# A change to a kernel

A Trainium2 kernel in raw Bass. Each change is traced through the code before it is run; then its result is given, and at the end why.

## The inputs

From the reference program:

~~~python
kernel_name = 'mk_hybrid_d2_jaxref_r8_86ac23'
~~~

The reference program's inputs, by name, type and shape:

~~~text
L0_attn_a_x: float32 [4, 512, 128]
L0_attn_a_Wq: float32 [1024, 128]
L0_attn_a_Wk: float32 [1024, 128]
L0_attn_a_Wv: float32 [1024, 128]
L0_attn_a_Wg: float32 [8, 128]
L0_attn_a_bg: float32 [8]
L0_attn_a_Wo: float32 [128, 1024]
L0_attn_a_qk_gain: float32 []
L0_attn_b_norm1_w: float32 [128]
L0_attn_b_norm2_w: float32 [128]
L0_attn_b_g_wq: float32 [128, 128]
L0_attn_b_g_kv_down: float32 [128, 32]
L0_attn_b_g_k_up: float32 [32, 32]
L0_attn_b_g_v_up: float32 [32, 32]
L0_attn_b_g_wo: float32 [128, 128]
L0_attn_b_l_wq: float32 [128, 128]
L0_attn_b_l_wk: float32 [128, 32]
L0_attn_b_l_wv: float32 [128, 32]
L0_attn_b_l_wo: float32 [128, 128]
L0_ffn_wqkv: float32 [2, 128, 1536]
L0_ffn_q_scale: float32 [2, 64]
L0_ffn_k_scale: float32 [2, 64]
L0_ffn_wo: float32 [2, 512, 128]
L0_ffn_ln_g: float32 [2, 128]
L0_ffn_ln_b: float32 [2, 128]
L0_ffn_w1: float32 [2, 128, 682]
L0_ffn_b1: float32 [2, 682]
L0_ffn_w2: float32 [2, 341, 128]
L0_ffn_b2: float32 [2, 128]
L1_attn_a_Wq: float32 [128, 128]
L1_attn_a_Wk: float32 [128, 128]
L1_attn_a_Wv: float32 [128, 128]
L1_attn_a_Wfc: float32 [128, 128]
L1_attn_b_ln_gamma: float32 [128]
L1_attn_b_ln_beta: float32 [128]
L1_attn_b_q_gamma: float32 [64]
L1_attn_b_k_gamma: float32 [64]
L1_attn_b_w_q: float32 [128, 128]
L1_attn_b_w_k: float32 [128, 128]
L1_attn_b_w_v: float32 [128, 128]
L1_attn_b_w_o: float32 [128, 128]
L1_attn_b_b_o: float32 [128]
L1_ffn_Ws: float32 [8, 128]
L1_ffn_bs: float32 [8]
L1_ffn_W1: float32 [8, 128, 128]
L1_ffn_b1: float32 [8, 128]
L1_ffn_W2: float32 [8, 128, 128]
L1_ffn_b2: float32 [8, 128]
~~~

## The kernel

This version passes the check below. Parts that the changes do not touch are left out, as marked.

~~~python
from contextlib import ExitStack
import numpy as np
import concourse.bass as bass
from concourse import mybir
STAGES = 8
ALU = mybir.AluOpType
ACT = mybir.ActivationFunctionType
F32 = mybir.dt.float32
U32 = mybir.dt.uint32
AX = mybir.AxisListType.X
P = 128
PAIR = 8
NP = 2
NB = 4
S = 512
NT = S // P
D = 128
HA, CH = 8, 64
HEADS = NB * HA
HF, DF = 8, 64
# ... lines 21 to 26 left out
NG, NR, HD = 4, 4, 8
HB = NG * NR
LW = 32
E = 8
TT = NB * NT
# ... lines 32 to 80 left out
WEIGHTS = [("a_qkv", 3072), ("a_wo", 1024), ("a_wg", 8),
# ... lines 82 to 85 left out
           ("c_qkv", 384), ("c_fc", 128),
# ... lines 87 to 89 left out
def program(nc, x_in, w_in, c_in, r_in, out, scratch, c_at):
# ... lines 91 to 93 left out
    with ExitStack() as ctx:
        def sb(name, shape, dt=F32):
            return ctx.enter_context(nc.sbuf_tensor(name, shape, dt))
        Wt, Ct, Rt = sb("weights", [P, w_cols]), sb("consts", [P, c_cols]), sb("rows", [P, r_cols])
        def W(name, a=0, b=None):
            at, w = w_at[name]
            return Wt[:, at + a:at + (w if b is None else b)]
# ... lines 101 to 107 left out
        ps = ctx.enter_context(nc.psum_tensor("ps", [P, 8, 512], F32))
# ... lines 109 to 111 left out
        X = sb("X", [P, TT, D])
        XB = sb("XB", [P, 2 * NT, D])
        Y = sb("Y", [P, TT, D])
        stats = sb("stats", [P, TT, 6])
        mv = sb("mv", [P, TT, 2])
        rstd = sb("rstd", [P, 80])
        xT = sb("xT", [P, S])
        tabs = sb("tabs", [P, 2, 4, NT * DF])
        arena = sb("arena", [P, 24576])
        taken = [0]
        def carve(n):
            at = taken[0]
            taken[0] += n
            assert taken[0] <= 24576, taken
            return arena[:, at:at + n]
# ... lines 127 to 137 left out
        small = sb("small", [P, 6, 16])
# ... lines 139 to 158 left out
        g_ss = sb("g_ss", [P, 2, 16])
        g_small = sb("g_small", [P, 4, 8])
        g_mn, g_ri, g_rs = g_small[:, 0, :], g_small[:, 1, :], g_small[:, 2:4, :]
        g_rstd = sb("g_rstd", [P, 2, NT])
# ... lines 163 to 174 left out
        b_p = carve(2 * 4 * 1280).rearrange("p (z g t) -> p z g t", z=2, g=NG)
        b_vx = carve(2 * NT * P).rearrange("p (k j g d) -> p k j g d", k=2, j=NT, g=NG)
        b_ri = sb("b_ri", [P, NR, NT, NG])
        b_ms, b_rs = sb("b_ms", [P, NT]), sb("b_rs", [P, 84])
        taken[0] = 0
        c_xT = carve(2 * 512).rearrange("p (z t) -> p z t", z=2)
        c_kv = carve(4 * 256).rearrange("p (z n) -> p z n", z=4)
        c_prod = carve(2 * 2048).rearrange("p (z d n) -> p z d n", z=2, d=HD)
        c_mix = carve(2 * 2048).rearrange("p (z n) -> p z n", z=2)
# ... lines 184 to 190 stand in the diff
        m_sq = carve(1024)
        m_qn, m_kn = (carve(512).rearrange("p (j d) -> p j d", j=NT) for _ in range(2))
        m_p = carve(2 * 1024).rearrange("p (z h s) -> p z h s", z=2, h=2)
        m_pT = carve(2 * 1024).rearrange("p (z h j t) -> p z h j t", z=2, h=2, j=NT)
        m_wv = carve(P)
        m_w = carve(2 * P).rearrange("p (h d) -> p h d", h=2)
        m_rs = sb("m_rs", [P, 2, 2])
        m_rn = sb("m_rn", [P, 16])
        taken[0] = 0
# ... lines 200 to 203 left out
        e_back = carve(2048).rearrange("p (i d) -> p i d", i=TT)
        e_ohT = carve(2048)
        e_small = carve(8 * 128).rearrange("p (k i e) -> p k i e", k=8, i=TT)
        e_lg, e_ex, e_pr, e_oh, e_cand, e_tot, e_pre, e_pos = (e_small[:, k] for k in range(8))
        e_m = carve(6 * 16).rearrange("p (k i) -> p k i", k=6)
        e_eo = carve(8)
        e_idx = sb("e_idx", [P, TT], U32)
        names = """lent0 lent1 lent2 lent3 ln_out pow_in pow_out dve_step act_step stage_end
            a_zero a_xT_ps a_xT a_gate_ps a_gate_in a_decay a_gsum a_gamma a_qk a_sq a_ss a_rn a_qn a_kn a_qt a_qT
# ... lines 213 to 219 stand in the diff
        sems = {n: ctx.enter_context(nc.semaphore(n)) for n in own}
        lent = [n for n in own if n[:2] == "a_" or n[:4] == "lent"]
        for stage in ("b_", "c_", "m_"):
            sems.update(zip([n for n in names if n[:2] == stage], [sems[n] for n in lent]))
        s = type("Sems", (), sems)
        batch_go = ctx.enter_context(nc.semaphore("batch_go"))
        batch_done = ctx.enter_context(nc.semaphore("batch_done"))
        batch_seen = ctx.enter_context(nc.semaphore("batch_seen"))
        s_loaded = ctx.enter_context(nc.semaphore("s_loaded"))
# ... lines 229 to 236 left out
        g_names = """zero ln var root4 yt hin pq pk sqq sqk rk rq ss ka qa root qt kt qin kin s ttr exp pt pin
            v vin vx0 vx1 vx2 vx3 pv os ot oin out add sh h2 hnt hnin gate gin val gelu mid b2 down y dve_step pool_step""".split()
        gs = type("GSems", (), {n: ctx.enter_context(nc.semaphore("g_" + n)) for n in g_names})
# ... lines 240 to 255 left out
        def need(eng, sem, n):
            if n > 0:
                eng.wait_ge(sem, n)
        @block.tensor
        def _(pe):
            mm, tr = pe.matmul, pe.transpose
# ... lines 262 to 265 left out
            def linear_attention():
                def turn_x(t):
                    z = (t + 4) // HA
                    pe.wait_ge(gs.ln, z + 1)
                    need(pe, s.a_yT, heads_by(t - 1))
                    for j in range(NT):
                        last = tr(ps[:, 6, j * P:(j + 1) * P], Y[:, NT * z + j, :], ident)
                    last.then_inc(s.a_xT_ps, 1)
                def gates(t):
# ... lines 275 to 277 left out
                    for j in range(NT):
                        last = mm(ps[:, 6, j * HA:(j + 1) * HA], a_xT[:, z % 2, j * P:(j + 1) * P], W("a_wg"),
                                  start=True, stop=True)
                    last.then_inc(s.a_gate_ps, 1)
                def decays(t):
# ... lines 283 to 286 left out
                    for i in range(NT - 1):
                        n, at = 2 * (NT - 1 - i), cross_at(i)
                        to = ps[:, 6, HA * at:HA * (at + n)].rearrange("p (n h) -> p n h", h=HA)
                        mm(to, C("cross"), log(i, n), start=i == 0, stop=True, skip_group_check=True)
                        for j in range(i + 1, NT):
                            k = 2 * (j - i) - 1
                            last = mm(to[:, k:k + 1], C("half0"), log(j, 1), start=False, stop=True,
                                      skip_group_check=True)
                            if j < NT - 1:
                                mm(to[:, k + 1:n], C("ones"), log(j, n - k - 1), start=False, stop=True,
                                   skip_group_check=True)
                    last.then_inc(s.a_gsum, 1)
                def project_qk(n):
# ... lines 300 to 302 left out
                    for c in range(2):
                        for j in range(NT):
                            last = mm(ps[:, c, j * P:(j + 1) * P], a_xT[:, z % 2, j * P:(j + 1) * P],
                                      W("a_qkv", 1024 * c + h * P, 1024 * c + (h + 1) * P), start=True, stop=True)
                    last.then_inc(s.a_qk, 1)
                def project_v(n):
                    z, h = n // HA, n % HA
                    need(pe, s.a_kT, n)
                    for j in range(NT):
                        last = mm(ps[:, 2, j * P:(j + 1) * P], a_xT[:, z % 2, j * P:(j + 1) * P],
                                  W("a_qkv", 2048 + h * P, 2048 + (h + 1) * P), start=True, stop=True)
# ... lines 314 to 326 left out
                def scores(n):
# ... lines 328 to 330 left out
                    for j in range(NT):
                        last = mm(ps[:, 3, j * P:(j + 1) * P], a_qT[:, n % 2, j * P:(j + 1) * P],
# ... lines 333 to 394 left out
            def windows(F):
# ... lines 396 to 481 left out
                def turn_y(g, t):
                    need(pe, gs.os, n0 + tiles_by(t - 2))
                    need(pe, gs.hin, m0 + g)
                    if g < NB:
                        pe.wait_ge(gs.ln, 2 * NB * F + NB + g + 1)
                    else:
                        pe.wait_ge(gs.y, m0 + g - NB + 1)
                    transposes(3, lambda j: Y[:, NT * (g % NB) + j, :]).then_inc(gs.yt, 1)
# ... lines 490 to 542 left out
            def small_heads():
                unit = lambda U: (U // NR, U % NR, U < 16)
                def prepare(k, i):
                    glob = k < NB
                    if i == 0:
                        if glob:
                            pe.wait_ge(gs.ln, 2 * NB + k + 1)
# ... lines 550 to 552 left out
                        transposes(4, lambda j: Y[:, NT * (k % NB) + j, :]).then_inc(s.b_xT_ps, 1)
                    elif i == 2 and glob:
                        pe.wait_ge(s.b_hT, k + 1)
                        need(pe, s.b_kT_in, k)
                        mm(ps[0:32, 5, :], W("b_down"), xT[:, :], start=True, stop=True).then_inc(s.b_lat_ps, 1)
                    elif i == 4:
# ... lines 559 to 562 left out
                        for j in range(NT):
                            t = slice(j * P, (j + 1) * P)
                            mm(ps[:, 4, t], xT[:, t], W("b_gq" if glob else "b_lq"), start=True, stop=True)
                        for j in range(NT):
                            t = slice(j * P, (j + 1) * P)
                            o = ps[:, 5, 64 * j:64 * j + 64]
                            if glob:
                                last = mm(o, b_latT[0:32, t], W("b_up")[0:32, :], start=True, stop=True)
                            else:
                                last = mm(o, xT[:, t], W("b_lkv"), start=True, stop=True)
                        last.then_inc(s.b_kvq, 1)
                    elif i == 12:
                        pe.wait_ge(s.b_rope, k + 1)
                        pe.wait_ge(s.b_qn, k + 1)
                        transposes(4, lambda j: b_qr[:, j, 0:HB, :].rearrange("p h d -> p (h d)"))
                        pe.wait_ge(s.b_kr, k + 1)
                        transposes(5, lambda j: b_kr[:, j].rearrange("p g r d -> p (g r d)")).then_inc(s.b_tps, 1)
                def scores(U, j, gp):
# ... lines 581 to 587 left out
                    for hh in range(2):
                        rows = slice(64 * gp + 32 * hh, 64 * gp + 32 * hh + 32)
                        last = mm(ps[:, 2 * (st % 2) + hh, 0:n], b_kT[rows, k % 2, r, j * P:(j + 1) * P],
                                  b_qT[rows, k % 2, j * P:j * P + n], start=True, stop=True)
                    last.then_inc(s.b_s, 1)
                def values(U, j):
# ... lines 594 to 599 left out
                    for g in range(NG):
                        rows = slice(32 * g, 32 * g + 32)
                        last = mm(ps[rows, 6 + U % 2, j * P:j * P + n], b_vx[:, k % 2, j, g, :],
# ... lines 603 to 605 left out
                def finish(U, j):
# ... lines 607 to 611 left out
                    if U % NR == 1 and 0 <= k < 2 * NB:
# ... lines 613 to 616 left out
                        elif j == 3:
                            pe.wait_ge(s.b_oT_in, k + 1)
                            for i in range(NT):
                                last = mm(ps[:, 7, i * P:(i + 1) * P], b_oT[:, i * P:(i + 1) * P],
                                          W("b_gwo" if k < NB else "b_lwo"), start=True, stop=True)
# ... lines 622 to 626 left out
                    for j in range(NT):
                        if U < 32:
                            scores(U, j, 0)
                            scores(U, j, 1)
                        finish(U, j)
                        if U < 28:
                            prepare(U // NR + 1, NR * (U % NR) + j)
                        if 1 <= U <= 32:
                            values(U - 1, j)
            def head_attention():
# ... lines 637 to 644 stand in the diff
                    need(pe, s.c_shift, u - 1)
                    for d in range(HD):
                        last = mm(ps[:, 2 + u % 2, 0:256], ident, c_prod[:, u % 2, d, :], start=d == 0, stop=d == HD - 1)
                    last.then_inc(s.c_s, 1)
                def turn_x(z):
                    pe.wait_ge(gs.ln, 4 * NB + z + 1)
                    need(pe, s.c_xT, z)
                    transposes(4, lambda j: Y[:, NT * z + j, :]).then_inc(s.c_xT_ps, 1)
                def rows_out(z):
                    pe.wait_ge(s.c_os, NT * z + NT)
                    need(pe, s.c_oT, z)
                    transposes(5, lambda j: c_os[:, z % 2, j, :]).then_inc(s.c_oT_ps, 1)
                    pe.wait_ge(s.c_oT, z + 1)
                    need(pe, s.c_add, z)
                    for j in range(NT):
                        last = mm(ps[:, 6, j * P:(j + 1) * P], c_oT[:, j * P:(j + 1) * P], W("c_fc"),
                                  start=True, stop=True)
                    last.then_inc(s.c_out, 1)
# ... lines 663 to 672 left out
            def full_attention():
                def fold_weights():
                    tr(ps[:, 7, 0:P], W("d_qkv", 2 * P, 3 * P), ident).then_inc(s.m_wv_ps, 1)
                    pe.wait_ge(s.m_wv, 1)
                    for h in range(2):
                        rows = slice(DF * h, DF * h + DF)
                        last = mm(ps[:, 5 + h, 0:P], m_wv[rows, :], W("d_wo")[rows, :], start=True, stop=True)
                    last.then_inc(s.m_w_ps, 1)
                def turn_x(z):
                    pe.wait_ge(gs.ln, 5 * NB + z + 1)
                    need(pe, s.m_vin, 2 * z)
                    transposes(7, lambda j: Y[:, NT * z + j, :]).then_inc(s.m_xT_ps, 1)
                def project_qk(z):
# ... lines 686 to 689 left out
                    for c in range(2):
                        for j in range(NT):
                            last = mm(ps[:, 5 + c, j * P:(j + 1) * P], m_xT[:, z % 2, j * P:(j + 1) * P],
                                      W("d_qkv", 128 * c, 128 * c + 128), start=True, stop=True)
                    last.then_inc(s.m_qk, 1)
                def project_v(z, h):
                    need(pe, s.m_vin, 2 * z + h)
                    for j in range(NT):
                        last = mm(ps[:, 7, j * P:(j + 1) * P], m_xT[:, z % 2, j * P:(j + 1) * P], m_w[:, h, :],
# ... lines 699 to 704 left out
                def scores(n):
# ... lines 706 to 709 left out
                    for h in range(2):
                        rows = slice(DF * h, DF * h + DF)
                        last = mm(ps[:, h, :], m_qT[rows, z % 2, i * P:(i + 1) * P], m_kT[rows, z % 2, :],
# ... lines 713 to 722 left out
                def values(n):
# ... lines 724 to 728 left out
                    for h in range(2):
                        for j in range(NT):
                            last = mm(ps[:, 4, h * P:(h + 1) * P], m_pT[:, n % 2, h, j, :], m_v[:, z % 2, h, j, :],
# ... lines 732 to 752 left out
            def experts(k):
# ... lines 754 to 767 left out
                mm(ps[:, 3, 128:256], C("ones"), oh, start=True, stop=True).then_inc(es.e_rank_ps, 1)
# ... lines 769 to 841 left out
        def _(act):
            steps_done = Count()
            after = chain(act, s.act_step, steps_done)
            copy = lambda o, i: act.activation(o, i, ACT.Copy)
            def linear_attention():
                def keep_x(t):
# ... lines 848 to 850 left out
                    copy(a_xT[:, z % 2, :], ps[:, 6, :]).then_inc(s.a_xT, 1)
                def log_gates(t):
# ... lines 853 to 856 left out
                    act.activation(g, g, ACT.Ln, bias=1.0).then_inc(s.a_decay, 1)
                def decays(t):
# ... lines 859 to 861 left out
                    act.activation(a_dec[:, z % 2], ps[:, 6, 0:96].rearrange("p (n h) -> p n h", h=HA), ACT.Exp,
                                   scale=-1.0).then_inc(s.a_gamma, 1)
                def exps(n):
                    c = 4 * (n % 2)
                    act.wait_ge(s.a_max, n + 1)
                    need(act, s.a_p, n)
                    for j in range(NT):
                        last = act.activation(a_e[:, j, :], a_sc[:, j, :], ACT.Exp, bias=nma[:, c + j:c + j + 1],
                                              scale=-1.0, accum_out=rsa[:, c + j:c + j + 1])
                    last.then_inc(s.a_exp, 1)
# ... lines 872 to 877 left out
                def keep_y(n):
                    act.wait_ge(s.a_y, n + 1)
                    need(act, s.a_wo, n - 1)
                    copy(a_yT[:, n % 2, :], ps[:, 6, :]).then_inc(s.a_yT, 1)
                def keep_q(n):
                    act.wait_ge(s.a_qt, n + 1)
                    need(act, s.a_st, n - 1)
                    copy(a_qT[:, n % 2, :], ps[:, 2, :]).then_inc(s.a_qT, 1)
                def keep_k(n):
                    act.wait_ge(s.a_kt, n + 1)
                    need(act, s.a_st, n - 1)
                    copy(a_kT[:, n % 2, :], ps[:, 2, :]).then_inc(s.a_kT, 1)
                def squares(n):
                    act.wait_ge(s.a_qk, n + 1)
                    need(act, s.a_ss, n)
                    act.activation(a_sq[:, :, 0:P], ps[:, 0:2, :].rearrange("p b (j d) -> p (b j) d", d=P), ACT.Square,
                                   scale=float(P) ** -0.5)\
                        .then_inc(s.a_sq, 1)
                def keep_probs(n):
                    act.wait_ge(s.a_pt, n + 1)
                    need(act, s.a_y, n - 1)
                    copy(a_mt[:, n % 2, :, 0:P], ps[:, 3, :].rearrange("p (j t) -> p j t", j=NT)).then_inc(s.a_pT, 1)
                def keep_values(n):
                    act.wait_ge(s.a_v, n + 1)
                    need(act, s.a_y, n - 3)
                    copy(a_v[:, n % 4], ps[:, 2, :].rearrange("p (j d) -> p j d", j=NT)).then_inc(s.a_vin, 1)
# ... lines 904 to 925 left out
            def windows(F):
# ... lines 927 to 934 left out
                def keep_values(n):
# ... lines 936 to 940 left out
                    copy(g_v[:, j, :], ps[:, 2, :]).then_inc(gs.vin, 1)
                def keep_qk(n):
# ... lines 943 to 945 left out
                    copy(g_qT, ps[:, 6, :].rearrange("p (c t) -> p c t", c=4)).then_inc(gs.qin, 1)
                    act.wait_ge(gs.kt, N + 1)
                    copy(g_kT[:, :, WIN + j * P:WIN + (j + 1) * P], ps[:, 7, :].rearrange("p (c t) -> p c t", c=4))\
                        .then_inc(gs.kin, 1)
                def keep_out(n):
# ... lines 951 to 953 left out
                    copy(g_oT, ps[:, 2, :].rearrange("p (c t) -> p c t", c=4)).then_inc(gs.oin, 1)
                def exps(n, hf):
                    N = n0 + n
                    act.wait_ge(gs.ttr, 2 * N + hf + 1)
                    need(act, gs.pt, 2 * N - 3 + hf)
                    for i in range(4):
                        h = 2 * i + hf
                        last = act.activation(g_p[:, n % 2, 4 * hf + i, :], g_sc[:, 4 * hf + i, :], ACT.Exp, scale=-1.0,
                                              bias=g_mn[:, h:h + 1], accum_out=g_rs[:, n % 2, h:h + 1])
                    last.then_inc(gs.exp, 1)
                def keep_probs(n, hf):
# ... lines 965 to 967 left out
                    copy(g_pT[:, 4 * hf:4 * hf + 4, :], ps[:, 6 + hf, :].rearrange("p (h t) -> p h t", h=4))\
                        .then_inc(gs.pin, 1)
                def keep_h(g):
                    act.wait_ge(gs.yt, m0 + g + 1)
                    need(act, gs.v, NT * (m0 + g - 1))
                    copy(g_hT[0:64, g % 2, :], ps[0:64, 3, :])
                    copy(g_hT[64:128, g % 2, 1:S], ps[64:128, 3, 0:S - 1]).then_inc(gs.hin, 1)
                def keep_hn(g):
# ... lines 976 to 978 left out
                    act.activation(g_hnT, ps[:, 5, :], ACT.Identity, scale=W("f_cols", 8 * l, 8 * l + 1),
                                   bias=W("f_cols", 8 * l + 1, 8 * l + 2)).then_inc(gs.hnin, 1)
                def keep_gate(g, c):
# ... lines 982 to 984 left out
                    bias = W("f_cols", 8 * l + 2 + c, 8 * l + 3 + c)
                    act.activation(g_gb[0:m, c, :], ps[0:m, 4 + c % 2, :], ACT.Identity, bias=bias[0:m, :])\
# ... lines 987 to 992 left out
                for t in range(-4, TILES + 9):
# ... lines 994 to 1004 left out
                    if live(t):
                        exps(t, 0)
# ... lines 1007 to 1011 left out
                    if live(t):
                        exps(t, 1)
# ... lines 1014 to 1017 left out
            def small_heads():
                def finish(U, j):
                    k = (U - 5) // NR
                    if U % NR == 1 and 0 <= k < 2 * NB and j == 2:
                        act.wait_ge(s.b_oT_ps, k + 1)
                        copy(b_oT, ps[:, 7, :]).then_inc(s.b_oT_in, 1)
                def prepare(k, i):
                    glob = k < NB
                    if i == 1:
                        act.wait_ge(s.b_xT_ps, k + 1)
                        act.activation(xT[:, :], ps[:, 4, :], ACT.Copy, scale=W("b_norm", 1 - glob, 2 - glob))\
                            .then_inc(s.b_hT, 1)
                    elif i == 3 and glob:
                        act.wait_ge(s.b_lat_ps, k + 1)
                        copy(b_latT[0:32, :], ps[0:32, 5, :]).then_inc(s.b_lat_in, 1)
                    elif i == 7:
                        act.wait_ge(s.b_ss, k + 1)
                        after(act.activation(b_rs[:, :], b_rs[:, :], ACT.Ln))
                        act.activation(b_rs[:, :], b_rs[:, :], ACT.Exp, scale=-0.5).then_inc(s.b_rn, 1)
                    elif i == 13:
                        act.wait_ge(s.b_tps, k + 1)
                        copy(b_qT[:, k % 2], ps[:, 4, :]).then_inc(s.b_qT_in, 1)
                for i in range(16):
                    prepare(0, i)
                for U in range(34):
                    k, glob = U // NR, U < 16
                    for j in range(NT):
                        if U < 32:
                            for gp in range(2):
                                st = 8 * U + 2 * j + gp
                                act.wait_ge(s.b_s, st + 1)
                                if j == 0 and gp == 0:
                                    need(act, s.b_pv, U - 1)
                                n, at, b = small_width(glob, j), small_at(glob, j), 2 * (st % 2)
                                act.activation(b_p[:, U % 2, 2 * gp:2 * gp + 2, at:at + n], ps[:, b:b + 2, 0:n],
                                               ACT.Exp, scale=float(HD) ** -0.5).then_inc(s.b_exp, 1)
                        finish(U, j)
# ... lines 1055 to 1060 stand in the diff
                    copy(c_kv[:, u % 4, :], ps[:, u % 2, 128:384]).then_inc(s.c_kv, 1)
# ... lines 1062 to 1070 stand in the diff
                    if 0 <= t + 1 < TT:
                        keep_kv(t + 1)
                    if t >= 6 and (t - 6) % NT == 0:
                        z = (t - 6) // NT
# ... lines 1075 to 1082 stand in the diff
                    act.wait_ge(s.m_xT_ps, z + 1)
                    need(act, s.m_v, 2 * z - 2)
                    act.activation(m_xT[:, z % 2, :], ps[:, 7, :], ACT.Identity, scale=W("d_cols", 0, 1),
                                   bias=W("d_cols", 1, 2)).then_inc(s.m_xT, 1)
                def squares(z):
                    act.wait_ge(s.m_qk, z + 1)
                    need(act, s.m_ss, z)
                    act.activation(m_sq.rearrange("p (b n) -> p b n", b=2), ps[:, 5:7, :], ACT.Square)\
                        .then_inc(s.m_sq, 1)
                def keep_values(z, h):
                    act.wait_ge(s.m_v, 2 * z + h + 1)
                    need(act, s.m_pv, NT * (z - 1))
                    copy(m_v[:, z % 2, h], ps[:, 7, :].rearrange("p (j d) -> p j d", j=NT)).then_inc(s.m_vin, 1)
                def keep_q(z):
                    act.wait_ge(s.m_tq, z + 1)
                    need(act, s.m_s, NT * (z - 1))
                    act.activation(m_qT[:, z % 2, :], ps[:, 5, :], ACT.Copy, scale=W("d_cols", 2, 3)).then_inc(s.m_qT, 1)
                def exps(n):
                    c = 2 * (n % 2)
                    act.wait_ge(s.m_max, n + 1)
                    need(act, s.m_tp, n - 1)
                    need(act, s.m_out, n - 1)
                    for h in range(2):
                        last = act.activation(m_p[:, n % 2, h, :], ps[:, h, :], ACT.Exp, bias=nma[:, c + h:c + h + 1],
                                              scale=scale, accum_out=m_rs[:, n % 2, h:h + 1])
                    last.then_inc(s.m_exp, 1)
                def keep_probs(n):
                    act.wait_ge(s.m_tp, n + 1)
                    need(act, s.m_pv, n - 1)
                    copy(m_pT[:, n % 2, 0], ps[:, 2, :].rearrange("p (j t) -> p j t", j=NT)).then_inc(s.m_pT_a, 1)
                act.wait_ge(s.m_wv_ps, 1)
                copy(m_wv, ps[:, 7, 0:P]).then_inc(s.m_wv, 1)
                act.wait_ge(s.m_w_ps, 1)
                copy(m_w, ps[:, 5:7, 0:P]).then_inc(s.m_w, 1)
                for t in range(-4, TT):
                    if rows_at(t):
                        exps(t)
# ... lines 1120 to 1132 left out
            def experts(k):
                for c in range(NB):
                    act.wait_ge(es.e_xT_ps, NB * k + c + 1)
                    copy(e_xT[:, c * 512:(c + 1) * 512], ps[:, c % 2, :]).then_inc(es.e_xT_in, 1)
                act.wait_ge(es.e_shift, k + 1)
                act.activation(e_ex, e_lg, ACT.Exp).then_inc(es.e_expd, 1)
                for c in range(NB):
                    act.wait_ge(es.e_xsT_ps, NB * k + c + 1)
                    copy(e_xT[:, c * 512:(c + 1) * 512], ps[:, c % 2, :]).then_inc(es.e_xsT_in, 1)
                act.wait_ge(es.e_oT_ps, k + 1)
                copy(e_ohT[0:E, :].rearrange("p (b n) -> p b n", b=4), ps[0:E, 4:8, :]).then_inc(es.e_oT_in, 1)
                act.wait_ge(es.e_b2_ps, k + 1)
                copy(e_acc.rearrange("p i d -> p (i d)").rearrange("p (b n) -> p b n", b=4), ps[:, 4:8, :])\
                    .then_inc(es.e_b2_in, 1)
                n = E * NB
                for q in range(n):
# ... lines 1149 to 1152 left out
                    act.activation(e_h[:, q % 2, :], ps[:, 4 + q % 2, :], ACT.Relu, bias=W("e_b1", e, e + 1))\
# ... lines 1154 to 1196 left out
        def _(dve):
            steps_done, asked, stepped, rooted = Count(), Count(), Count(), Count()
# ... lines 1199 to 1202 left out
            tt, ts, stt = dve.tensor_tensor, dve.tensor_scalar, dve.scalar_tensor_tensor
# ... lines 1204 to 1227 left out
            def norm_var(k, twice=False):
# ... lines 1229 to 1233 left out
                if twice:
                    ts(g_rstd[:, k, :], v, 1.0 + EPS5, EPS5 * EPS5, ALU.mult, ALU.add).then_inc(gs.var, 1)
                else:
                    ts(g_rstd[:, k, :], v, EPS5, None, ALU.add).then_inc(gs.var, 1)
                rooted.next()
            def norm_apply(k, dst, src, done):
                dve.wait_ge(gs.root4, rooted.n)
                for j in range(NT):
                    last = ts(dst[:, j, :], src[:, j, :], mv[:, NT * k + j, 0:1], g_rstd[:, k, j:j + 1],
                              ALU.subtract, ALU.mult)
                last.then_inc(done, 1)
            def linear_attention():
# ... lines 1246 to 1263 left out
                def normalise(n):
# ... lines 1265 to 1270 left out
                    tt(a_kn, view(1), wide(a_rn[:, n % 2, 4:8], [P, NT, P], 2), ALU.mult).then_inc(s.a_kn, 1)
# ... lines 1272 to 1287 left out
                def sums(n):
                    r = a_rn[:, n % 2, :]
                    if n == 0:
                        dve.wait_ge(s.a_zero, 1)
                    dve.wait_ge(s.a_sq, n + 1)
                    need(dve, s.a_kn, n - 1)
                    dve.tensor_reduce(r, a_sq, AX, ALU.add).then_inc(s.a_ss, 1)
# ... lines 1295 to 1330 left out
            def windows(F):
                n0, m0 = TILES * F, GROUPS * F
                heads = lambda t: t.rearrange("p (h d) -> p h d", h=HF)
                def norm_out(n):
                    N = n0 + n
                    dve.wait_ge(gs.pv, N + 1)
                    need(dve, gs.ot, N)
                    tt(heads(g_os), heads(ps[:, 3, :]), wide(g_ri, [P, HF, DF], 2), ALU.mult).then_inc(gs.os, 1)
# ... lines 1339 to 1349 left out
                def rope(src, low, tabs_at, l, j, done):
                    table = lambda i: wide(tabs[:, l, i, j * DF:(j + 1) * DF], [P, HF, DF], 1)
                    tt(heads(low[0]), heads(src), table(tabs_at), ALU.mult)
                    tt(heads(low[1]), heads(src), table(tabs_at + 1), ALU.mult).then_inc(done, 1)
# ... lines 1354 to 1361 left out
                def add_out(n):
                    i = n % TT
                    dve.wait_ge(gs.out, n0 + n + 1)
                    tt(Y[:, i, :], Y[:, i, :], ps[:, 2, 0:D], ALU.add).then_inc(gs.add, 1)
                def sums(n):
                    dve.wait_ge(gs.sqk, n0 + n + 1)
                    ss = g_ss[:, n % 2, :]
                    need(dve, gs.ttr, 2 * (n0 + n) - 2)
                    after(dve.tensor_reduce(ss, g_sqr.rearrange("p (h d) -> p h d", h=16), AX, ALU.add), True)
                    ts(ss, ss, 1e-24, None, ALU.max).then_inc(gs.ss, 1)
# ... lines 1372 to 1376 left out
                def mid(g, c):
# ... lines 1378 to 1381 left out
                    bias = W("f_cols", 8 * l + 5 + c, 8 * l + 6 + c)
# ... lines 1383 to 1390 left out
                for t in range(-4, TILES + 9):
# ... lines 1392 to 1426 left out
                    if live(t - 1):
                        dve.wait_ge(gs.dve_step, stepped.n)
                        norm_out(t - 1)
                dve.wait_ge(gs.y, m0 + GROUPS)
            def small_heads():
                flat = lambda a: a.rearrange("p j h d -> p (j h) d")
                stream = lambda k: Y[:, NT * (k % NB):NT * (k % NB) + NT, :]
                def fresh(z):
                    x = X[:, NT * z:NT * z + NT, :]
                    norm_stats(0, x)
                    norm_var(0)
                    norm_apply(0, stream(z), x, gs.ln)
                def prepare(k, i):
# ... lines 1440 to 1442 left out
                    if i == 0:
                        if glob:
                            dve.wait_ge(gs.ln, 2 * NB + k + 1)
# ... lines 1446 to 1448 left out
                        after(tt(b_sq[:, :, 0:D], y, y, ALU.mult))
                        need(dve, s.b_qn, k)
                        after(dve.tensor_reduce(b_rs[:, 80:84], b_sq[:, :, 0:D], AX, ALU.add))
                        after(ts(b_rs[:, 80:84], b_rs[:, 80:84], 1.0 / D, EPS6, ALU.mult, ALU.add))
                        after(ts(b_ms[:, :], b_rs[:, 80:84], EPS6, None, ALU.mult))
                    elif i == 5:
                        dve.wait_ge(s.b_kvq, k + 1)
                        dve.tensor_copy(b_qk[:, :, 0:HB, :], q.rearrange("p j (h d) -> p j h d", h=HB))
                        after(dve.tensor_copy(b_qk[:, :, HB:20, :], kv[:, :, 0:32].rearrange("p j (h d) -> p j h d", h=NG)))
                        after(tt(b_sq[:, :, :], b_qk.rearrange("p j h d -> p j (h d)"),
                                 b_qk.rearrange("p j h d -> p j (h d)"), ALU.mult))
                    elif i == 6:
# ... lines 1461 to 1463 left out
                        stt(ss, ss, 1.0 / HD, wide(b_ms[:, :], [P, NT, 20], 2), ALU.mult, ALU.add).then_inc(s.b_ss, 1)
                    elif i == 8:
# ... lines 1466 to 1469 left out
                        after(tt(flat(b_qk), flat(b_qk), wide(b_rs[:, 0:80], [P, 80, HD], 2), ALU.mult))
                        tt(b_vx[:, k % 2, :, :, 0:HD], kv[:, :, 32:64].rearrange("p j (h d) -> p j h d", h=NG),
                           b_rs[:, 80:84].unsqueeze(2).unsqueeze(3).broadcast_to([P, NT, NG, HD]), ALU.mult)\
                            .then_inc(s.b_qn, 1)
                    elif i == 9:
# ... lines 1475 to 1477 left out
                        tt(b_t[0], b_qk, cos, ALU.mult)
                        tt(b_t[1], b_qk, sin, ALU.mult).then_inc(s.b_rt, 1)
                    elif i == 11:
                        dve.wait_ge(s.b_rope, k + 1)
                        need(dve, s.b_tps, k)
                        for r in range(NR):
                            ins = dve.tensor_copy(b_kr[:, :, :, r, :], b_qr[:, :, HB:20, :])
                        ins.then_inc(s.b_kr, 1)
                    elif i == 13:
                        dve.wait_ge(s.b_tps, k + 1)
                        for r in range(NR):
                            ins = ts(b_kT[:, k % 2, r, :], ps[:, 5, :], C("rows", r, r + 1), None, ALU.mult)
                        ins.then_inc(s.b_kT_in, 1)
                def mask(U, j):
# ... lines 1492 to 1496 left out
                    tt(v, v, m.unsqueeze(1).broadcast_to([P, NG, n]), ALU.mult).then_inc(s.b_mask_v, 1)
                def finish(U, j):
# ... lines 1499 to 1503 left out
                    if j == 1 and 0 <= V < 32:
# ... lines 1505 to 1511 left out
                        tt(b_os[:, :, :, r, :], o[:, :, :, 0:HD], wide(b_ri[:, r], [P, NT, NG, HD], 3), ALU.mult)\
                            .then_inc(s.b_div, 1)
                    k = (U - 5) // NR
                    if U % NR == 1 and 0 <= k < 2 * NB and j == 3:
                        dve.wait_ge(s.b_out, k + 1)
                        to = stream(k) if k < NB else X[:, NT * (k - NB):NT * (k - NB) + NT, :]
# ... lines 1518 to 1524 left out
                        fresh(1)
                for U in range(34):
                    for j in range(NT):
                        finish(U, j)
                        if U < 32 and j % 2:
                            mask(U, j)
                        if U < 28:
                            prepare(U // NR + 1, NR * (U % NR) + j)
                        if j == 2 and U in (2, 6):
# ... lines 1534 to 1540 stand in the diff
                    need(dve, s.c_s, u - 1)
                    tt(c_prod[:, u % 2].rearrange("p d (h t) -> p d h t", h=HB),
                       heads(ps[:, u % 2, 0:128]).unsqueeze(3).broadcast_to(full),
                       heads(c_kv[:, u % 4, 0:128]).unsqueeze(2).broadcast_to(full), ALU.mult).then_inc(s.c_prod, 1)
                def shift(u):
                    dve.wait_ge(s.c_s, u + 1)
                    need(dve, s.c_mix, u - 1)
                    need(dve, s.c_sum, u - 1)
                    need(dve, s.c_shift, u)
                    sc = ps[:, 2 + u % 2, 0:256].rearrange("p (h t) -> p h t", h=HB)
                    after(dve.tensor_reduce(mxa[:, :], sc, AX, ALU.max))
                    tt(c_e[:, u % 2], sc, wide(mxa[:, :], [P, HB, HB], 2), ALU.subtract).then_inc(s.c_shift, 1)
                def sums(u):
                    r = c_sums[:, u % 2, :]
                    dve.wait_ge(s.c_exp, u + 1)
                    need(dve, s.c_os, u - 1)
                    after(dve.tensor_reduce(r, c_e[:, u % 2], AX, ALU.add))
                    dve.reciprocal(r, r).then_inc(s.c_sum, 1)
                def values(u):
                    z, j = u // NT, u % NT
                    dve.wait_ge(s.c_mix, u + 1)
                    dve.wait_ge(s.c_sum, u + 1)
                    need(dve, s.c_oT_ps, z - 1)
                    red = ps[:, 7, 0:P]
                    need(dve, s.c_os, u)
# ... lines 1566 to 1586 stand in the diff
                        dve.wait_ge(s.c_out, z + 1)
                        tt(x, x, ps[:, 6, :].rearrange("p (j d) -> p j d", j=NT), ALU.add).then_inc(s.c_add, 1)
                dve.wait_ge(s.c_add, NB)
            def full_attention():
                scale = float(DF) ** -0.5
                stream = lambda z: X[:, NT * z:NT * z + NT, :]
                def sums(z):
                    dve.wait_ge(s.m_sq, z + 1)
                    need(dve, s.m_norm, z)
                    after(dve.tensor_reduce(m_rn[:, :], m_sq.rearrange("p (n d) -> p n d", d=DF), AX, ALU.add))
                    ts(m_rn[:, :], m_rn[:, :], 1.0 / DF, 1e-16, ALU.mult, ALU.max).then_inc(s.m_ss, 1)
                def normalise(z):
                    dve.wait_ge(s.m_rn, z + 1)
                    need(dve, s.m_tk, z)
                    for c, dst in enumerate((m_qn, m_kn)):
                        src = ps[:, 5 + c, :].rearrange("p (n d) -> p n d", d=DF)
                        ins = tt(dst.rearrange("p j (h d) -> p (j h) d", d=DF), src,
                                 wide(m_rn[:, 8 * c:8 * c + 8], [P, 8, DF], 2), ALU.mult)
                    ins.then_inc(s.m_norm, 1)
                def keep_k(z):
                    dve.wait_ge(s.m_tk, z + 1)
                    need(dve, s.m_s, NT * (z - 1))
                    ts(m_kT[:, z % 2, :], ps[:, 6, :], W("d_cols", 3, 4), None, ALU.mult).then_inc(s.m_kT, 1)
                def maxima(n):
# ... lines 1611 to 1614 left out
                    ts(nma[:, c:c + 2], mxa[:, c:c + 2], -scale, None, ALU.mult).then_inc(s.m_max, 1)
# ... lines 1616 to 1620 left out
                def add_rows(n):
                    x, r = X[:, n, :], m_rs[:, n % 2, :]
# ... lines 1623 to 1625 left out
                    stt(x, ps[:, 4, 0:P], r[:, 0:1], x, ALU.mult, ALU.add).then_inc(s.m_half, 1)
                    dve.wait_ge(s.m_half, n + 1)
                    stt(x, ps[:, 4, P:2 * P], r[:, 1:2], x, ALU.mult, ALU.add).then_inc(s.m_out, 1)
                for t in range(-6, TT + 1):
# ... lines 1630 to 1635 left out
                    if z < NB and r == 1:
                        norm_apply(0, Y[:, NT * z:NT * z + NT, :], stream(z), gs.ln)
                    z, r = (t + 4) // NT, (t + 4) % NT
                    if 0 <= z < NB and r == 2:
                        sums(z)
# ... lines 1641 to 1649 left out
            def experts(k):
# ... lines 1651 to 1654 left out
                layer_norm(X, e_xl, TT, EPS5).then_inc(es.e_ln, 1)
# ... lines 1656 to 1662 left out
                step(tt(e_pr, e_ex, three(e_m[:, 2]), ALU.mult))
                step(dve.tensor_reduce(e_m[:, 3], e_pr, AX, ALU.max))
                step(tt(e_cand, e_pr, three(e_m[:, 3]), ALU.is_equal))
                step(tt(e_cand, e_cand, wide(C("iota8"), [P, TT, E], 1), ALU.mult))
                step(dve.tensor_reduce(e_m[:, 4], e_cand, AX, ALU.min))
                tt(e_oh, wide(C("iota8"), [P, TT, E], 1), three(e_m[:, 4]), ALU.is_equal)
                tt(e_xl, e_xl, e_m[:, 3].unsqueeze(2).broadcast_to([P, TT, D]), ALU.mult).then_inc(es.e_probs, 1)
# ... lines 1670 to 1681 left out
                step(tt(e_pos, e_pos, e_oh, ALU.mult))
# ... lines 1683 to 1686 left out
                for q in range(n):
# ... lines 1688 to 1691 left out
                    for j in range(NT):
                        i = NT * c + j
                        ins = stt(e_acc[:, i, :], ps[:, 6 + q % 2, j * P:(j + 1) * P], e_oh[:, i, e:e + 1],
                                  e_acc[:, i, :], ALU.mult, ALU.add)
                    ins.then_inc(es.e_acc_in, 1)
                dve.wait_ge(es.e_back_in, 16 * (k + 1))
                tt(X[:, :, :], X[:, :, :], e_back, ALU.add).then_inc(es.e_out, 1)
# ... lines 1699 to 1744 left out
        def _(pool):
            asked, stepped, rooted = Count(), Count(), Count()
# ... lines 1747 to 1753 left out
            def linear_attention():
                def root4():
                    pool.wait_ge(gs.var, rooted.next())
                    pool.tensor_tensor(g_rstd[:, 0, :], g_rstd[:, 0, :], C("neghalf", 0, NT), ALU.pow)\
                        .then_inc(gs.root4, 1)
# ... lines 1759 to 1779 left out
                for t in range(-6, HEADS):
# ... lines 1781 to 1784 left out
                    if begins(t, -6):
                        root4()
                        pool.wait_ge(gs.root4, rooted.n)
            def small_heads():
# ... lines 1789 to 1792 left out
                def root4():
                    pool.wait_ge(gs.var, rooted.next())
                    pool.tensor_tensor(g_rstd[:, 0, :], g_rstd[:, 0, :], C("neghalf", 0, NT), ALU.pow)\
                        .then_inc(gs.root4, 1)
                def prepare(k, i):
# ... lines 1798 to 1803 left out
                    elif i == 2 and k > NB:
                        z = k - NB - 1
                        pool.wait_ge(s.b_add, z + 1)
                        x = X[:, NT * z:NT * z + NT, :]
                        pool.tensor_tensor(x, x, Y[:, NT * z:NT * z + NT, :], ALU.add).then_inc(s.b_xy, 1)
                root4()
                for i in range(16):
                    if i == 7:
                        root4()
                    prepare(0, i)
                for U in range(34):
                    glob = U < 16
                    for j in range(NT):
                        if U < 32 and j % 2 == 0:
# ... lines 1818 to 1821 left out
                            pool.tensor_tensor(v, v, m.unsqueeze(1).broadcast_to([P, NG, n]), ALU.mult)\
# ... lines 1823 to 1825 left out
                        if j == 2 and U in (2, 6):
                            root4()
            def windows(F):
                n0, m0 = TILES * F, GROUPS * F
                halves = lambda t: t.rearrange("p (h a d) -> p h a d", h=HF, a=2)
                heads = lambda t: t.rearrange("p (h d) -> p h d", h=HF)
                def root4(k):
                    pool.wait_ge(gs.var, rooted.next())
                    pool.tensor_tensor(g_rstd[:, k, :], g_rstd[:, k, :], C("neghalf", 0, NT), ALU.pow)\
                        .then_inc(gs.root4, 1)
# ... lines 1836 to 1844 left out
                def roots(n):
# ... lines 1846 to 1849 left out
                    pool.tensor_tensor(heads(g_kr), heads(g_kr),
                                       ss[:, 8:16].unsqueeze(2).broadcast_to([P, HF, DF]), ALU.mult).then_inc(gs.ka, 1)
                    pool.tensor_tensor(ss[:, 0:8], ss[:, 0:8], C("neghalf", 0, 8), ALU.pow).then_inc(gs.root, 1)
                def add_bias(g):
# ... lines 1854 to 1856 left out
                    x, y = X[:, NT * z:NT * z + NT, :], Y[:, NT * z:NT * z + NT, :]
# ... lines 1858 to 1868 left out
                for t in range(-4, TILES + 9):
                    if at_step(t, -4) and t < 12:
                        root4(0)
                    if at_step(t, 7):
                        root4(1)
                    if live(t + 2):
                        turn_pairs(t + 2)
                        roots(t + 2)
                    if at_step(t, 8):
                        add_bias((t - 8) // 4)
            def head_attention():
                def mix(u):
                    pool.wait_ge(s.c_exp, u + 1)
                    need(pool, s.c_os, u - 1)
                    full = [P, HB, HD, HB]
                    vals = c_kv[:, u % 4, 128:256].rearrange("p (t d) -> p d t", t=HB)
# ... lines 1885 to 1892 stand in the diff
                        pool.wait_ge(gs.var, rooted.next())
                        pool.tensor_tensor(g_rstd[:, 0, :], g_rstd[:, 0, :], C("neghalf", 0, NT), ALU.pow)\
                            .then_inc(gs.root4, 1)
            def full_attention():
                for t in range(-6, TT):
                    z, r = (t + 6) // NT, (t + 6) % NT
                    if z < NB and r == 0:
                        pool.wait_ge(gs.var, rooted.next())
                        pool.tensor_tensor(g_rstd[:, 0, :], g_rstd[:, 0, :], C("neghalf", 0, NT), ALU.pow)\
                            .then_inc(gs.root4, 1)
                    if z < NB and r == 2:
                        x = X[:, NT * z:NT * z + NT, :]
                        pool.wait_ge(gs.ln, 5 * NB + z + 1)
# ... lines 1906 to 1957 left out
        def _(sp):
            sp.dma_start(X[:, :, :], x_in.rearrange("b (t p) d -> p (b t) d", p=P)).then_inc(s_x, 16)
# ... lines 1960 to 1971 left out
            def windows(F):
# ... lines 1973 to 1980 left out
                def shift(g):
                    z = NT * (g % NB)
                    sp.wait_ge(gs.add, n0 + NT * g + NT)
                    need(sp, gs.h2, m0 + g)
                    sp.dma_start(g_h[:, :, 0:64], Y[:, z:z + NT, 0:64]).then_inc(gs.sh, 16)
                    sp.dma_start(g_h[1:P, :, 64:128], Y[0:P - 1, z:z + NT, 64:128]).then_inc(gs.sh, 16)
                    sp.dma_start(g_h[0:1, 1:NT, 64:128], Y[P - 1:P, z:z + NT - 1, 64:128]).then_inc(gs.sh, 16)
                sp.wait_ge(gs.zero, F + 1)
                for t in range(-4, TILES + 9):
                    if at_step(t, 5):
                        shift((t - 5) // 4)
# ... lines 1992 to 2023 left out
            sp.dma_start(out.rearrange("b (t p) d -> p (b t) d", p=P), X[:, :, :]).then_inc(s_store, 16)
# ... lines 2025 to 2118 left out
~~~

## The check

Each version is built for the chip and then run in the instruction-level simulator with its race detector on. The run must end, and the outputs must be finite and agree with the reference within bounds. A version can fail by a data race, a semaphore race, a deadlock, NaN or inf, wrong values, a read of memory that it has not written, or a refusal by the build. The simulator fills memory that was never written with NaN and refuses most reads of bytes that still belong to an earlier tile. The race detector takes semaphore waits and drains, with what follows from them, as order. Queue order serves between TensorE's matmuls and transposes, except in the row-tile case below; on another engine it does not order a compute instruction's write after an earlier compute instruction's read, whatever the distance. It also counts as data races, when nothing orders them, two engines on one PSUM bank and 32-partition quadrant, reads included; two matmuls from different row tiles of one tiling mode into one bank and quadrant; and two Pool instructions in which different Q7 cores both read or both write the same 16 partitions, the cores being counted from each operand's start partition. A wait on an engine's compute instruction covers its earlier compute instructions. Most reads of SBUF or PSUM bytes last written under another tensor's name are refused, padding included.

## Change 1, to the kernel above

~~~diff
--- before.py
+++ after.py
@@ -184,7 +184,9 @@
         c_e = carve(2 * 256).rearrange("p (z h t) -> p z h t", z=2, h=HB)
         c_os = carve(2 * 512).rearrange("p (z j n) -> p z j n", z=2, j=NT)
         c_oT = carve(512)
+        c_w = carve(384)
         c_sums = sb("c_sums", [P, 2, HB])
+        c_nm = sb("c_nm", [P, NT])
         taken[0] = 0
         m_xT, m_qT, m_kT = (carve(2 * 512).rearrange("p (z t) -> p z t", z=2) for _ in range(3))
         m_v = carve(2 * 1024).rearrange("p (z h j d) -> p z h j d", z=2, h=2, j=NT)
@@ -213,7 +215,7 @@
             a_kt a_kT a_s a_st a_max a_exp a_raw a_sum a_p a_pt a_pT a_cross a_y a_yT a_wo a_add a_v a_vin
             b_zero b_xT_ps b_hT b_lat_ps b_lat_in b_kvq b_ss b_rn b_qn b_rt b_rope b_kr b_tps b_qT_in b_kT_in
             b_s b_exp b_mask_p b_mask_v b_pv b_o_in b_rT b_div b_oT_ps b_oT_in b_out b_add b_xy
-            c_xT_ps c_xT c_qkv c_kv c_prod c_s c_shift c_exp c_sum c_mix c_os c_oT_ps c_oT c_out c_add
+            c_w c_nm c_xT_ps c_xT c_qkv c_kv c_prod c_s c_shift c_exp c_sum c_mix c_os c_oT_ps c_oT c_out c_add
             m_wv_ps m_wv m_w_ps m_w m_xT_ps m_xT m_qk m_sq m_ss m_rn m_norm m_tq m_qT m_tk m_kT m_v m_vin m_xb
             m_s m_max m_exp m_tp m_pT_a m_pT_b m_pv m_half m_out""".split()
         own = [n for n in names if n[:2] not in ("b_", "c_", "m_")]
@@ -637,8 +639,9 @@
                 def project(u):
                     z, j = u // NT, u % NT
                     pe.wait_ge(s.c_xT, z + 1)
+                    pe.wait_ge(s.c_w, 1)
                     need(pe, s.c_prod, u - 1)
-                    mm(ps[:, u % 2, 0:384], c_xT[:, z % 2, j * P:(j + 1) * P], W("c_qkv"), start=True, stop=True)\
+                    mm(ps[:, u % 2, 0:384], c_xT[:, z % 2, j * P:(j + 1) * P], c_w, start=True, stop=True)\
                         .then_inc(s.c_qkv, 1)
                 def sum_products(u):
                     pe.wait_ge(s.c_prod, u + 1)
@@ -1055,6 +1058,12 @@
                         if U < 28:
                             prepare(k + 1, NR * (U % NR) + j)
             def head_attention():
+                def norm_out(z):
+                    act.wait_ge(s.c_nm, z + 1)
+                    for j in range(NT):
+                        last = act.activation(Y[:, NT * z + j, :], X[:, NT * z + j, :], ACT.Identity,
+                                              scale=g_rstd[:, 0, j:j + 1], bias=c_nm[:, j:j + 1])
+                    last.then_inc(gs.ln, 1)
                 def keep_kv(u):
                     act.wait_ge(s.c_qkv, u + 1)
                     need(act, s.c_mix, u - 3)
@@ -1062,9 +1071,15 @@
                 def exps(u):
                     act.wait_ge(s.c_shift, u + 1)
                     act.activation(c_e[:, u % 2], c_e[:, u % 2], ACT.Exp, scale=float(HD) ** -0.5).then_inc(s.c_exp, 1)
-                for t in range(-3, TT + 3):
+                copy(c_w[:, 0:256].rearrange("p (b d h) -> p b d h", b=2, h=HB),
+                     W("c_qkv", 0, 256).rearrange("p (b h d) -> p b d h", b=2, h=HB))
+                copy(c_w[:, 256:384], W("c_qkv", 256, 384)).then_inc(s.c_w, 1)
+                for t in range(-5, TT + 3):
+                    z = (t + 5) // NT
+                    if (t + 5) % NT == 0 and z < NB:
+                        norm_out(z)
                     z = (t + 3) // NT
-                    if (t + 3) % NT == 0 and z < NB:
+                    if (t + 3) % NT == 0 and 0 <= z < NB:
                         act.wait_ge(s.c_xT_ps, z + 1)
                         need(act, s.c_qkv, NT * (z - 1))
                         copy(c_xT[:, z % 2, :], ps[:, 4, :]).then_inc(s.c_xT, 1)
@@ -1075,8 +1090,8 @@
                         act.wait_ge(s.c_oT_ps, z + 1)
                         need(act, s.c_out, z)
                         copy(c_oT, ps[:, 5, :]).then_inc(s.c_oT, 1)
-                    if 0 <= t < TT:
-                        exps(t)
+                    if 0 <= t - 1 < TT:
+                        exps(t - 1)
             def full_attention():
                 scale = float(DF) ** -0.5
                 def keep_x(z):
@@ -1534,7 +1549,7 @@
                             fresh(U // 4 + 2)
                 dve.wait_ge(s.b_add, 2 * NB)
             def head_attention():
-                heads = lambda ap: ap.rearrange("p (h d) -> p d h", h=HB)
+                heads = lambda ap: ap.rearrange("p (d h) -> p d h", h=HB)
                 full = [P, HD, HB, HB]
                 def products(u):
                     dve.wait_ge(s.c_kv, u + 1)
@@ -1566,21 +1581,23 @@
                     after(dve.tensor_reduce(red, c_mix[:, u % 2].rearrange("p (n t) -> p n t", t=HB), AX, ALU.add))
                     tt(c_os[:, z % 2, j, :].rearrange("p (h d) -> p h d", h=HB), red.rearrange("p (h d) -> p h d", h=HB),
                        wide(c_sums[:, u % 2, :], [P, HB, HD], 2), ALU.mult).then_inc(s.c_os, 1)
-                for t in range(-5, TT + 4):
+                for t in range(-6, TT + 4):
                     if 0 <= t < TT:
                         products(t)
                     if 0 <= t - 1 < TT:
-                        sums(t - 1)
+                        shift(t - 1)
                     if 0 <= t - 2 < TT:
                         values(t - 2)
-                    if 0 <= t < TT:
-                        shift(t)
-                    z, r = (t + 5) // NT, (t + 5) % NT
+                    if 0 <= t - 1 < TT:
+                        sums(t - 1)
+                    z, r = (t + 6) // NT, (t + 6) % NT
                     if z < NB and r == 0:
                         norm_stats(0, X[:, NT * z:NT * z + NT, :])
                         norm_var(0)
                     if z < NB and r == 1:
-                        norm_apply(0, Y[:, NT * z:NT * z + NT, :], X[:, NT * z:NT * z + NT, :], gs.ln)
+                        dve.wait_ge(gs.root4, rooted.n)
+                        need(dve, gs.ln, 4 * NB + z)
+                        stt(c_nm[:, :], mv[:, 0:NT, 0], -1.0, g_rstd[:, 0, :], ALU.mult, ALU.mult).then_inc(s.c_nm, 1)
                     if t >= 7 and (t - 7) % NT == 0:
                         z = (t - 7) // NT
                         x = X[:, NT * z:NT * z + NT, :]
@@ -1885,8 +1902,8 @@
                     pool.tensor_tensor(c_mix[:, u % 2].rearrange("p (h d t) -> p h d t", h=HB, t=HB),
                                        c_e[:, u % 2].unsqueeze(2).broadcast_to(full),
                                        vals.unsqueeze(1).broadcast_to(full), ALU.mult).then_inc(s.c_mix, 1)
-                for t in range(-5, TT + 1):
-                    z, r = (t + 5) // NT, (t + 5) % NT
+                for t in range(-6, TT + 1):
+                    z, r = (t + 6) // NT, (t + 6) % NT
                     if 0 <= t - 1 < TT:
                         mix(t - 1)
                     if z < NB and r == 0:
~~~

### Trace

1. The diff, hunk by hunk.
- Carves `c_w` (384 floats of arena) and adds `c_nm` [P, 4] in SBUF.
- Adds semaphore names `c_w` and `c_nm` ahead of the other `c_` names.
- `project` waits `s.c_w` and takes `c_w` as moving operand (banks 0 and 1).
- ScalarE gets `norm_out(z)`: reads X, `g_rstd[:, 0]`, `c_nm`; writes Y; increments `gs.ln`.
- ScalarE copies the weights into `c_w`, its loop starts at -5, and exps lag by one (`exps(t - 1)`).
- `heads` on VectorE reads (d h).
- VectorE's loop starts at -6, the order becomes products(t), shift(t-1), values(t-2), sums(t-1); `norm_apply` gives way to an `stt` into `c_nm`.
- The Pool loop starts at -6.

2. Do the new names fit? There are now 17 `c_` names, zipped with lent0..lent3 and the `a_` names, of which far more exist. The `c_` names only move to other physical semaphores. Clearing between stages lies in left-out lines; the reuse of one semaphore by all stages already depends on it.

3. Is `c_w` laid out for its readers? In: (b h d) with b=2, h=16, d=8, 256 columns, viewed p b d h. Out: (b d h), the same [P, 2, 8, 16]. Columns 256:384 stay (h d). So q and k leave the matmul as (d h), which `"p (d h) -> p d h"` reads; v keeps the order `mix` reads with `"p (t d) -> p d t"`. The second copy increments `s.c_w`, and a wait on it covers the first copy. `pe.wait_ge(s.c_w, 1)` stands before the matmul. This agrees.

4. Space and operands. The arena's printed c carves are 1024+1024+4096+4096+512+1024+512+384 = 12672 of 24576. Scale and bias of the new activation are [P, 1] SBUF operands, which ScalarE accepts. `c_nm` = -mean*rstd, so rstd*x + c_nm is the former value.

5. `gs.ln` counts. TensorE waits 16+z+1 in this stage, and ScalarE makes the four increments 17..20. VectorE made the earlier ones in other stages, whose boundary code is not printed. Within this stage there is one incrementer only.

6. Who reads `g_rstd[:, 0, :]`, and is it free for rewriting? Before the change VectorE itself read it in `norm_apply`. Now ScalarE does: `scale=g_rstd[:, 0, j:j + 1]`. VectorE by hand:
- t=-6: (z=0, r=0) `norm_stats`, `norm_var(0)` writes `g_rstd[:, 0]`. Pool raises it in place.
- t=-5: (z=0, r=1) waits root4, needs `gs.ln` 16, writes `c_nm`, increments `s.c_nm` to 1.
- t=-4, -3: nothing.
- t=-2: (z=1, r=0) `norm_stats`, then `norm_var(0)`, whose `ts(g_rstd[:, k, :], v, EPS5, ...)` writes the same four columns.
- t=-1: (z=1, r=1) `need(dve, gs.ln, 4 * NB + z)` = 17.

7. Is the write at t=-2 ordered after `norm_out(0)`? That call starts only on `s.c_nm` 1 and makes four activations, then raises `gs.ln` to 17. VectorE first asks for 17 at t=-1, one trip after the write. That line protects `c_nm`, not `g_rstd`. No products, shift or values run at negative t, so no other printed VectorE wait reaches ScalarE. The Pool path does not help: root4 waits `gs.var`, not ScalarE, and its in-place pow at t=-2 is a second unguarded write. The start of `norm_var` and the body of `norm_stats` are left out; the verdict here rests on the printed caller and body lines. The engines are independent processors joined only by semaphores, as the Trainium skill's architecture page states. A read by ScalarE and writes by VectorE and Pool therefore stand unordered.

8. The later groups: norm_var for z=2 is at t=2. There VectorE has met `c_kv` in products(0), and `keep_kv(0)` follows `norm_out(1)` on ScalarE (both in its t=-1 trip), so the read is covered. For z=3 at t=6 the same path through `c_kv` covers `norm_out(2)`. Only the first reuse is open.

9. Can the new order stall? ScalarE at t=3: (3+5)=8, z=2, so `norm_out(2)` comes first and waits `s.c_nm` >= 3. Only at the end of that trip does it issue `exps(2)`. VectorE raises `s.c_nm` to 3 at its t=3 ((3+6)=9, z=2, r=1), near the end of the body. Before that it runs products(3), shift(2), values(1) and then `sums(t - 1)` = sums(2), which waits `c_exp` >= 3.

10. `c_exp` reaches 3 only with `exps(2)`, behind `norm_out(2)` in the ScalarE queue. At t=2 ScalarE issued `exps(1)`, giving 2. So ScalarE waits for `c_nm` 3, VectorE for `c_exp` 3: a closed cycle in trip t=3. At z=1 (t=-1) VectorE has no sums, so the cycle does not arise there. It would stop the run on any schedule that gets that far.

11. Other order changes. values(t-2) waits `c_sum` t-1, supplied by sums(t-2) one trip earlier. shift(t-1) waits `c_s` t, and TensorE's sum of t-1 needs `c_prod` t and `c_shift` t-2. `c_e` reuse is held by `need(dve, s.c_mix, u - 1)` and the `c_sum` need. `c_kv` has four slots with `c_mix` u-3. These hold; the TensorE loop itself is not printed.

12. Weighing. Two faults stand: the unordered rewrite of `g_rstd[:, 0]` at VectorE t=-2 against `norm_out(0)`, and the cycle at t=3. The rewrite comes five trips earlier, before any product is formed, and lacks an ordering wait on every schedule that the printed lines allow. With the detector on during the run, the forecast is that the data race is reported first; the deadlock is what would remain if a left-out line closed it, or if races were reported only after the run ends.

Verdict before the run: it fails with a data race (chance of passing: 2 in 100).

### Result

The version failed with a data race.

~~~text
RaceCondition: Single-core race (core 0)
WRITE(g_rstd) without proper synchronization with prior op READ(g_rstd) which is Activation instruction #1823, but this WRITE is only synchronized with Activation instructions through #1820.
Prior Instruction I-16254 : ACT Activation wait:S[lent1]>=1 out=[dt.float32@Y_set:[[2048, 128], [1, 128]]] in=[dt.float32@X_set:[[2048, 128], [1, 128]], dt.float32@c_nm_set:[[4, 128], [1, 1]], dt.float32@g_rstd_set:[[8, 128], [1, 1]], 0] func=ActivationFunctionType.Identity 
Current Instruction I-21380 : DVE TensorScalarPtr wait:S[g_dve_step]>=196 out=[dt.float32@g_rstd_set:[[8, 128], [1, 4]]] in=[dt.float32@mv_set+1:[[32, 128], [2, 4]], 0.00001] op0=AluOpType.add reverse0=False op1=AluOpType.bypass reverse1=False apply_transpose=False is_tensor_scalar_addr=False is_scalar_tensor_tensor=False is_tensor_tensor_scan=False negate_second_output=False  update:S[g_var]++1
~~~

## Trying a fix

Steps 6 and 7 found this: ScalarE #1823 is the last read in `norm_out(0)`, while VectorE's `add` 0.00001 write, `norm_var(0)` for z=1, is ordered only through #1820. The `gs.ln` wait must precede that write. Steps 9 and 10's cycle needs `norm_out` after `exps`.

~~~diff
--- before.py
+++ after.py
@@ -1076,7 +1076,4 @@
                 copy(c_w[:, 256:384], W("c_qkv", 256, 384)).then_inc(s.c_w, 1)
                 for t in range(-5, TT + 3):
-                    z = (t + 5) // NT
-                    if (t + 5) % NT == 0 and z < NB:
-                        norm_out(z)
                     z = (t + 3) // NT
                     if (t + 3) % NT == 0 and 0 <= z < NB:
@@ -1093,4 +1090,7 @@
                     if 0 <= t - 1 < TT:
                         exps(t - 1)
+                    z = (t + 5) // NT
+                    if (t + 5) % NT == 0 and z < NB:
+                        norm_out(z)
             def full_attention():
                 scale = float(DF) ** -0.5
@@ -1593,9 +1593,9 @@
                     z, r = (t + 6) // NT, (t + 6) % NT
                     if z < NB and r == 0:
+                        need(dve, gs.ln, 4 * NB + z)
                         norm_stats(0, X[:, NT * z:NT * z + NT, :])
                         norm_var(0)
                     if z < NB and r == 1:
                         dve.wait_ge(gs.root4, rooted.n)
-                        need(dve, gs.ln, 4 * NB + z)
                         stt(c_nm[:, :], mv[:, 0:NT, 0], -1.0, g_rstd[:, 0, :], ALU.mult, ALU.mult).then_inc(s.c_nm, 1)
                     if t >= 7 and (t - 7) % NT == 0:
~~~

The moved wait asks for 17, 18 and 19 at VectorE t=-2, 2 and 6, so each rewrite of `g_rstd` and `c_nm`, and through `gs.var` Pool's power, follows the previous `norm_out`. At t=3 `exps(2)` now releases `sums(2)` before `norm_out(2)` waits for `c_nm` 3. The main risk is the left-out TensorE loop: `turn_x` must not precede work that ScalarE needs before `norm_out`. The former VectorE order makes that unlikely. Chance of passing: 87 in 100.

The patched version passed the check.

The run met neither the race nor a deadlock; no hunk was tested alone, and the patched version was not run on a chip. The wait is a cure. It also holds `norm_stats` until the previous `norm_out` is done. No printed line shows a need for that, but the body of `norm_stats` is left out. One reading was false: "#1823 is the last read in `norm_out(0)`". Its X, Y and `g_rstd` views carry no offset, so it is the first, j=0.

## Why change 1 failed

Accesses on two engines to the same memory, one of them a write, need a semaphore between them: the Trainium skill's architecture page calls unsynced concurrent access to the same memory a real hazard. Before the change the reader was VectorE's own `norm_apply`, and VectorE's step-semaphore wait covers its earlier instructions, but not reads on ScalarE. A chip could scale group 0 with group 1's values (not run). For the cycle: an engine must not wait for a peer ahead of an instruction that the peer needs before it can raise that semaphore.

The trace in hindsight. Steps 6 and 7 decided it, naming the writers, the reader and the wait for 17 that came one trip late. The result settles the doubt over the left-out start of `norm_var` and the unprinted `norm_stats` body: nothing there ordered the write.

The deadlock of steps 9 and 10 recounts correctly, but no run reported it. The patched version lacks it: `norm_out(2)` stays in trip t=3 and now comes after `exps(2)`.

Steps 2, 5 and 11 leaned partly on left-out lines. So did the forecast, which inferred the place of TensorE's `turn_x` from the former VectorE order and called the risk unlikely; the pass shows no stall there.

To carry over. When a read moves from the engine that rewrites a buffer to another engine, check that the next rewrite is ordered after the new reader, by a wait on the reader itself, by a wait on a later compute instruction of the reader's engine as in step 8, or through other engines' semaphores; a wait that comes only before a neighbouring buffer's reuse may be too late.
